# A change to a kernel

A Trainium2 kernel in raw Bass. Each change is traced through the code before it is run; then its result is given, and at the end why.

## The inputs

From the reference program:

~~~python
kernel_name = 'mk_flamingo_gated_d1_seqx_r2_793fd1'
~~~

The reference program's inputs, by name, type and shape:

~~~text
x: float32 [4, 1024, 1024]
ctx_1024: float32 [4, 1024, 512]
g_xattn: float32 [1]
g_ffn: float32 [1]
L0_xattn_in_proj_w: float32 [1024, 512]
L0_xattn_conv_w: float32 [1024, 4]
L0_xattn_conv_b: float32 [1024]
L0_xattn_x_proj_w: float32 [64, 1024]
L0_xattn_dt_proj_w: float32 [1024, 32]
L0_xattn_dt_proj_b: float32 [1024]
L0_xattn_A_log: float32 [1024, 16]
L0_xattn_D: float32 [1024]
L0_ffn_gate_w: float32 [32, 1024]
L0_ffn_gate_bias: float32 [32]
L0_ffn_w1: float32 [32, 1024, 512]
L0_ffn_w2: float32 [32, 512, 1024]
L0_ffn_w3: float32 [32, 1024, 512]
L0_ffn_shared_gate: float32 [1024, 1024]
L0_ffn_shared_up: float32 [1024, 1024]
L0_ffn_shared_down: float32 [1024, 1024]
~~~

## The kernel

This version passes the check below. Parts that the changes do not touch are left out, as marked.

~~~python
from contextlib import ExitStack
import concourse.bass as bass
from concourse import mybir
P = 128
B, L, DM = 4, 1024, 512
DI, NST, DR, DC = 1024, 16, 32, 4
H, F, FS = 1024, 512, 1024
NE, TOPK, NG, TG = 32, 4, 4, 2
CAP = 2 * (2 * 512 * TOPK // NE)
NT = B * L
SCALE, EPS = 2.0, 1e-5
ET = DI // P
KD = DM // P
KH = H // P
TT = NT // P
ST = NE * CAP // P
TPE = CAP // P
# ... lines 18 to 23 left out
TB = 32
NC = L // TB
# ... lines 26 to 28 left out
ROW = NC * NH
# ... lines 30 to 34 left out
I32 = mybir.dt.int32
# ... lines 36 to 51 left out
class Semaphores(list):
    def __init__(self, nc, ctx):
        self.nc = nc
        ctx.callback(self.give_back)
# ... lines 56 to 76 left out
def inverse_root(st, dve, y, var, tmp):
    st.then(dve.tensor_scalar(tmp[:, 0:1], var, EPS, None, ALU.add))
    st.then(dve.tensor_scalar(tmp[:, 1:2].bitcast(I32), tmp[:, 0:1].bitcast(I32), 1, None, ALU.arith_shift_right))
    st.then(dve.tensor_scalar(y.bitcast(I32), tmp[:, 1:2].bitcast(I32), -1.0, float(0x5F3759DF), ALU.mult, ALU.add))
# ... lines 81 to 84 left out
def inverse_roots(st, dve, y, var, tmp):
    st.then(dve.tensor_scalar(tmp[:, 0, :], var, EPS, None, ALU.add))
    st.then(dve.tensor_scalar(tmp[:, 1, :].bitcast(I32), tmp[:, 0, :].bitcast(I32), 1, None, ALU.arith_shift_right))
    st.then(dve.tensor_scalar(y.bitcast(I32), tmp[:, 1, :].bitcast(I32), -1.0, float(0x5F3759DF), ALU.mult, ALU.add))
# ... lines 89 to 93 left out
def mamba_inputs(nc, io, dr, ident, arena, m0, taps, early):
    with ExitStack() as ctx:
        sb = lambda name, shape, dt=F32: ctx.enter_context(nc.sbuf_tensor(name, shape, dt))
        sem = Semaphores(nc, ctx)
# ... lines 98 to 138 left out
        psX = [ctx.enter_context(nc.psum_tensor(f"psX{i}", [P, L], F32)) for i in range(2)]
        psV = ctx.enter_context(nc.psum_tensor("psV", [P, L], F32))
        psD = ctx.enter_context(nc.psum_tensor("psD", [P, HB], F32))
        psN = ctx.enter_context(nc.psum_tensor("psN", [P, HB], F32))
# ... lines 143 to 195 left out
        block = ctx.enter_context(nc.Block())
# ... lines 197 to 227 left out
        def _(sp):
# ... lines 229 to 270 left out
            def store_du(q):
                for part, ready in ((0, s_duhi), (1, s_dulo)):
                    sp.wait_ge(ready, q + 1)
                    sp.dma_start(dr["duT"][q, part].rearrange("t (k j) e -> (t k) j e", j=ET), f32(duT[du_place(q)][:, part]))\
                        .then_inc(s_dust[part][du_place(q)] if q < Q - 1 else early["du_last"], 16)
# ... lines 276 to 284 left out
            def first_matrix():
# ... lines 286 to 288 left out
                for dst_, src_ in matrix_blocks(f32(m0[:]).rearrange("p (t r) -> p t r", t=TB), dr, 0, 0):
                    sp.dma_start(dst_, src_).then_inc(early["m"], 16)
            def first_du(part):
# ... lines 292 to 294 left out
                for twin in range(2):
                    sp.dma_start(f32(taps[part * 2 * TB + twin:(part + 1) * 2 * TB:2]), dr["duT"][0, twin]).then_inc(early["du"], 16)
# ... lines 297 to 713 left out
def selective_scan(nc, io, dr, ident, arena, m0, duT, early):
    with ExitStack() as ctx:
        sb = lambda name, shape, dt=F32: ctx.enter_context(nc.sbuf_tensor(name, shape, dt))
        sem = Semaphores(nc, ctx)
# ... lines 718 to 736 left out
        aux = sb("aux", [P, ET, P])
        da = [ctx.enter_context(nc.psum_tensor(f"da{i}", [P, L], F32)) for i in range(2)]
        psb = ctx.enter_context(nc.psum_tensor("psb", [P, CP, TB, GN], F32))
        psy = ctx.enter_context(nc.psum_tensor("psy", [P, ET, P], F32))
# ... lines 741 to 763 left out
        s_gated = sem("p2_gated")
        block = ctx.enter_context(nc.Block())
# ... lines 766 to 771 left out
        def _(sp):
# ... lines 773 to 792 left out
            def load_u(i):
                if i == 0:
                    sp.wait_ge(early["du_last"], 32)
# ... lines 796 to 800 left out
            def store(i):
                sp.wait_ge(s_gated, i + 1)
                sp.dma_start(dr["gated"][i // ET].rearrange("(t p) (e c) -> e p t c", p=P, c=P)[i % ET], aux[:])\
                    .then_inc(s_gst if i < NU - 1 else early["gated"], 16)
            def first_weights():
                sp.wait_ge(s_mm, 2 * ((NU - 1) * NST + NH))
                for mat, src_ in enumerate((io["w_sg"], io["w_su"])):
                    for half in range(2):
                        w0 = (2 * mat + half) * KH * HB // 2
                        sp.dma_start(arena[:, w0:w0 + KH * HB // 2].rearrange("p (k f) -> p k f", k=KH // 2),
                                     src_[:, 0:HB].rearrange("(h k p) f -> h p k f", h=2, p=P)[half]).then_inc(early["w3"][mat][half], 16)
            def first_tokens():
                sp.wait_ge(s_mm, 2 * SETS)
                sp.wait_ge(s_gst, 16 * ET)
                for t in range(2):
                    for i, src_ in enumerate((dr["gated"], io["x"])):
                        w0 = 2 * KH * HB + (2 * i + t) * H
                        sp.dma_start(arena[:, w0:w0 + H], src_.rearrange("b (t p) h -> (b t) p h", p=P)[t]).then_inc(early["x"][t], 16)
# ... lines 819 to 888 left out
        def _(dve):
# ... lines 890 to 904 left out
            dve.wait_ge(early["du_last"], 32)
# ... lines 906 to 917 left out
        def _(pe):
            def multiply_b(k):
                i, g, r = k // NST, (k % NST) // GN, k % GN
                if g == 0:
                    if i:
                        pe.wait_ge(s_du[r], i * 64)
                    elif r == 0:
                        pe.wait_ge(early["du"], 64)
                half = k % (ET * NST) // NH
                if k == 0:
                    pe.wait_ge(early["m"], 2 * TB // BAND * 16)
# ... lines 929 to 957 left out
def shared_pass(nc, io, dr, part, slots, weights, ids, xg, ident, arena, early, wsp=None, xT=None, out=None):
    route = part == 0
    with ExitStack() as ctx:
        nm = lambda name: f"{name}_s{part}"
        sb = lambda name, shape, dt=F32: ctx.enter_context(nc.sbuf_tensor(nm(name), shape, dt))
        ps = lambda name, shape: ctx.enter_context(nc.psum_tensor(nm(name), shape, F32))
        named = Semaphores(nc, ctx)
# ... lines 965 to 967 left out
        WN = KH * HB
# ... lines 969 to 980 left out
        if route:
# ... lines 982 to 992 left out
            tok = sb("tok", [P, 2], I32)
            step = sb("token_step", [P, 1], I32)
            zero = sb("zero_table", [P, NE * CAP // P], I32)
# ... lines 996 to 1004 left out
            si = sb("si", [P, 2, TOPK], I32)
            xTf = sb("xTf", [P, 2, KH, P])
            xin = rest[:, 2 * H:4 * H].rearrange("p (r h) -> p r h", r=2)
        else:
            y = raw.rearrange("p r (k h) -> p r k h", h=H)
            si = sb("si", [P, 2, TOPK], I32)
# ... lines 1011 to 1027 left out
        if route:
# ... lines 1029 to 1037 left out
            gated = dr["gated"].rearrange("b (t p) h -> (b t) p h", p=P)
# ... lines 1039 to 1043 left out
        block = ctx.enter_context(nc.Block())
# ... lines 1045 to 1054 left out
        def _(sp):
# ... lines 1056 to 1063 left out
            if route:
                sp.wait_ge(early["gated"], 16)
            def load(t, par):
                if route:
                    sp.dma_start(xt[:, par, :], gated[t]).then_inc(s_x[par], 16)
# ... lines 1069 to 1077 left out
            def store(t, par):
                sp.wait_ge(*((s_ac, t + 1) if route else (s_sum, t * SUMS + SUMS)))
                sp.dma_start(dr["acc"][t] if route else o[t], ac[:, par, :])\
                    .then_inc(early["acc"] if route and isinstance(t, int) and t == TT - 1 else s_acst[par], 16)
# ... lines 1082 to 1090 left out
            def first_expert():
                sp.wait_ge(s_wlo, 6)
                for m, src in enumerate((io["w1"], io["w3"])):
                    for half in range(2):
                        sp.dma_start(raw[:, m, halves[half]].rearrange("p (k f) -> p k f", k=KH // 2),
                                     src[0].rearrange("(h k p) f -> h p k f", h=2, p=P)[half]).then_inc(early["w4"][m][half], 16)
# ... lines 1097 to 1122 left out
            def first_ids():
# ... lines 1124 to 1126 left out
                for r in range(2 * TPE):
                    sp.dma_start(ids[:, r:r + 1], tab[r]).then_inc(early["ids"][r], 16)
# ... lines 1129 to 1135 left out
        if route:
            @block.gpsimd
            def _(pool):
                def add_x(j, par):
                    if isinstance(j, int) and j == 0:
                        pool.wait_ge(early["x"][par], 32)
# ... lines 1142 to 1170 left out
                for t in range(TPE):
                    pool.wait_ge(early["ids"][t], 16)
                    pool.sem_inc(s_carry, 1)
                    pool.indirect_dma_start(xg[:, t, :], None, dr["xn"],
                                            bass.IndirectOffsetOnAxis(ap=ids[:, t:t + 1], axis=0),
                                            bounds_check=NT - 1, oob_is_err=False).then_inc(early["gat"][t], 16)
        else:
            @block.gpsimd
            def _(pool):
                pool.memset(y, 0.0).then_inc(s_zero, 1)
                pool.wait_ge(s_zero, 1)
                pool.wait_ge(early["ob"], 16)
# ... lines 1183 to 1195 left out
        def _(pe):
# ... lines 1197 to 1229 left out
            def pair(j):
                for par in range(2):
# ... lines 1232 to 1235 left out
                    else:
                        if known and t == 0:
                            pe.wait_ge(early["xT"], 16)
# ... lines 1239 to 1249 left out
                    if not first:
                        h_transpose(t - 1)
                    after(pe, s_h, t)
                    up(psU, 1, par, s_u)
                    if route and not last:
                        x_transpose(t + 1, 1 - par)
                    if route and last:
                        positions(t, first)
                    if route and first:
                        pe.wait_ge(s_wlo, 6)
                    if not first:
                        down(t - 1)
                    if route and not last:
                        positions(t, first)
                        pe.wait_ge(s_xhi, 4 * t + 8)
                        logits(t + 1, 1 - par)
            def h_transpose(t):
                pe.wait_ge(s_h, t + 1)
                after(pe, s_hlo, t)
                for k in range(KF):
                    mm = pe.transpose(psH[:, k, :], sg[:, k * P:(k + 1) * P], ident[:])
                mm.then_inc(s_htr, 1)
            if route:
                x_transpose(0, 0)
            turns(pe, TT // 2, pair, last=True)
            h_transpose(TT - 1)
            down(TT - 1)
        @block.scalar
        def _(act):
            def gate_tanh():
                act.wait_ge(s_c, 16 * NCONST)
                act.activation(gate[:], gate[:], ACT.Tanh).then_inc(s_tanh, 1)
                act.wait_ge(s_tanh, 1)
            def weight_head(m):
                for half in range(2):
                    act.wait_ge(early["w3"][m][half] if m < 2 else s_raw[half], 16)
                    act.activation(wsp[:, m, 0, halves[half]], raw[:, m % 2, halves[half]], ACT.Copy).then_inc(s_whi, 1)
            def x_head(t, par, j):
                act.wait_ge(s_xtr, t + 1)
                after(act, s_u, t - 1)
                after(act, s_xtst[par], j * 16)
                for hb in range(2):
                    ks = slice(4 * hb, 4 * hb + 4)
                    act.activation(xT[:, par, 0, ks, :], psX[:, hb], ACT.Copy).then_inc(s_xhi, 1)
                    act.activation(xTf[:, par, ks, :], psX[:, hb], ACT.Copy).then_inc(s_xhi, 1)
            def pair(j):
                for par in range(2):
                    t, first, second, last = split(j, par)
                    if route and not second:
                        scaled_out(t - 2, j - 1, par)
                    if route and first:
                        logit_tanh(t, first)
                    if not first:
                        h_head(t - 1)
                    act.wait_ge(s_g, t + 1)
                    after(act, s_htr, t)
                    act.activation(sg[:], psG[:], ACT.Silu).then_inc(s_sg, 1)
                    if route and not last:
                        x_head(t + 1, 1 - par, j + par)
                        logit_tanh(t + 1, False)
                    if route and last:
                        expert_head(0)
            def logit_tanh(t, first):
                act.wait_ge(s_lg, t + 1)
                if not first:
                    act.wait_ge(s_ch, (t - 1) * ROUTE + 1)
                    act.wait_ge(s_posr, t)
                act.activation(th[:], psR[:, 0:NE], ACT.Tanh, scale=0.5).then_inc(s_th, 1)
            def expert_head(m):
                act.wait_ge((s_g, s_u)[m], TT)
                for half in range(2):
                    act.wait_ge(early["w4"][m][half], 16)
                    act.activation(wsp[:, m, 0, halves[half]], raw[:, m, halves[half]], ACT.Copy).then_inc(s_whi, 1)
            def h_head(t):
                act.wait_ge(s_htr, t + 1)
                after(act, s_d, t)
                act.activation(hT[:, 0], psH[:], ACT.Copy).then_inc(s_hhi, 1)
            def scaled_out(t, j, par):
                act.wait_ge(s_d, t + 1)
                after(act, s_acst[par], j * 16)
# ... lines 1330 to 1335 stand in the diff
                weight_head(2)
            else:
                act.wait_ge(early["ob"], 16)
                gate_tanh()
            turns(act, TT // 2, pair, last=True, first=2)
            if route:
                scaled_out(TT - 2, TT // 2 - 1, 0)
            h_head(TT - 1)
            if route:
                expert_head(1)
                scaled_out(TT - 1, TT // 2 - 1, 1)
        @block.vector
        def _(dve):
            f32 = lambda ap: ap.bitcast(F32)
            def x_rest(t, par):
                for hb in range(2):
                    ks = slice(4 * hb, 4 * hb + 4)
                    dve.wait_ge(s_xhi, 4 * t + 2 * (hb + 1))
                    dve.tensor_tensor(xT[:, par, 1, ks, :], psX[:, hb], f32(xT[:, par, 0, ks, :]), ALU.subtract)\
                        .then_inc(s_xlo, 1)
            def h_rest(t):
                dve.wait_ge(s_hhi, t + 1)
                dve.tensor_tensor(hT[:, 1], psH[:], f32(hT[:, 0]), ALU.subtract).then_inc(s_hlo, 1)
            def multiply(t):
                dve.wait_ge(s_sg, t + 1)
                dve.wait_ge(s_u, t + 1)
                dve.tensor_tensor(sg[:], sg[:], psU[:], ALU.mult).then_inc(s_h, 1)
            def finish(t, j, par):
                dve.wait_ge(s_acl[par], j * 32 + 32)
                dve.wait_ge(s_y[par], j * 16 * TOPK + 16 * TOPK)
                for k in range(TOPK):
                    if k:
                        dve.wait_ge(s_sum, t * SUMS + k)
                    dve.scalar_tensor_tensor(out=ac[:, par, :], in0=y[:, par, k, :], scalar=weights[:, bass.ds(t * TOPK + k, 1)],
                                             in1=ac[:, par, :], op0=ALU.mult, op1=ALU.add).then_inc(s_sum, 1)
                dve.wait_ge(s_d, t + 1)
                dve.scalar_tensor_tensor(out=x1t[:, par, :], in0=psO[:], scalar=gate[:, 0:1], in1=x1t[:, par, :],
                                         op0=ALU.mult, op1=ALU.add).then_inc(s_half, 1)
                dve.wait_ge(s_half, t + 1)
                dve.wait_ge(s_sum, t * SUMS + TOPK)
                dve.tensor_tensor(ac[:, par, :], ac[:, par, :], x1t[:, par, :], ALU.add).then_inc(s_sum, 1)
            if not route:
                dve.wait_ge(s_tanh, 1)
            if route:
                st = Steps(dve, s_ch, ROUTE)
                ln = Steps(dve, s_ln, ROOT + 2)
            def norm(t, j, par):
                ln.start(t)
                after(dve, s_xn, t)
                dve.wait_ge(s_add, t + 1)
                dve.bn_stats(stats[:, 0:6], xt[:, par, 0:HB])
                ln.then(dve.bn_stats(stats[:, 6:12], xt[:, par, HB:H]), s_fence)
                ln.then(dve.bn_aggr(mv[:], stats[:]))
                inverse_root(ln, dve, rstd[:], mv[:, 1:2], root)
                after(dve, s_xtr, t - 1)
                after(dve, s_xnst[par], j * 16)
                dve.tensor_scalar(xn[:, par, :], xt[:, par, :], mv[:, 0:1], rstd[:], ALU.subtract,
                                  ALU.mult).then_inc(s_xn, 1)
                ln.end()
            def choose(t):
                st.start(t)
                dve.wait_ge(s_th, t + 1)
                scf = sc[:].rearrange("p g e -> p (g e)")
                st.then(dve.tensor_scalar(scores[:], th[:], 0.5, 0.5, ALU.mult, ALU.add))
                st.then(dve.tensor_tensor(scf, scores[:], bias[:], ALU.add), s_fence)
                for g in range(NG):
                    ins = dve.max(gm[:, g, :], sc[:, g, :])
                st.then(ins)
                st.then(dve.tensor_tensor(gs[:], gm[:, :, 0], gm[:, :, 1], ALU.add))
                other = gs[:].unsqueeze(1).to_broadcast([P, NG, NG])
                mine = gs[:].unsqueeze(2).to_broadcast([P, NG, NG])
                st.then(dve.tensor_tensor(gt[:], other, mine, ALU.is_gt))
                st.then(dve.tensor_tensor(eq[:], other, mine, ALU.is_equal))
                st.then(dve.tensor_tensor(eq[:], eq[:], lower[:], ALU.mult))
                st.then(dve.tensor_tensor(gt[:], gt[:], eq[:], ALU.add))
                st.then(dve.tensor_reduce(rank[:], gt[:], AX, ALU.add))
                st.then(dve.tensor_scalar(rank[:], rank[:], float(TG), None, ALU.is_lt))
                st.then(dve.tensor_tensor(sc[:], sc[:], rank[:].unsqueeze(2).to_broadcast([P, NG, EG]), ALU.mult), s_fence)
                st.then(dve.max(m8[:], scf), s_fence)
                st.then(dve.max_index(i8[:], m8[:], scf))
# ... lines 1416 to 1498 left out
def experts(nc, io, dr, ids, xg, ident, arena, early, wsp, xT):
    with ExitStack() as ctx:
        sb = lambda name, shape, dt=F32: ctx.enter_context(nc.sbuf_tensor(name, shape, dt))
        ps = lambda name, shape: ctx.enter_context(nc.psum_tensor(name, shape, F32))
        sem = Semaphores(nc, ctx)
        KF = F // P
        WN = KH * F
        IR, WR, XT = 4, 4, 4
        raw = arena[:, 0:2 * WN].rearrange("p (r w) -> p r w", r=2)
        sg = sb("sg4", [P, TPE, F])
        hT = sb("hT4", [P, TPE, 2, KF, P], F32R)
        ob = sb("ob", [P, TPE, H])
        psG = [ps(f"psG4{t}", [P, F]) for t in range(TPE)]
        psU = [ps(f"psU4{t}", [P, F]) for t in range(TPE)]
# ... lines 1513 to 1516 left out
        s_gat = [sem(f"p4_rows_gathered{i}") for i in range(TPE)]
        s_obst = [sem(f"p4_rows_stored{i}") for i in range(TPE)]
# ... lines 1519 to 1531 left out
        block = ctx.enter_context(nc.Block())
# ... lines 1533 to 1538 left out
        HEAD = 2 * TPE
# ... lines 1540 to 1544 left out
        def gathered(eng, e, t):
            if isinstance(e, int) and e == 0:
                eng.wait_ge(early["gat"][t], 16)
# ... lines 1548 to 1555 left out
        def _(sp):
            tab = dr["tab"].rearrange("(s p) o -> s p o", p=P)
            def load_ids(s, r):
                sp.dma_start(ids[:, r:r + 1], tab[s]).then_inc(s_ids[r], 16)
# ... lines 1560 to 1570 left out
            def store_rows(e, t):
                sp.wait_ge(s_oa, TPE * e + t + 1)
                sp.wait_ge(s_ob, TPE * e + t + 1)
                sp.dma_start(dr["ob"].rearrange("(s p) h -> s p h", p=P)[TPE * e + t], ob[:, t, :])\
                    .then_inc(early["ob"] if t and isinstance(e, int) and e == NE - 1 else s_obst[t], 16)
            load_matrix(0, 0, 2)
            load_matrix(1, 1, 0)
            def expert(e, j, x):
# ... lines 1579 to 1581 left out
                if not (known and e + 2 >= NE):
                    for t in range(TPE):
                        gathered(sp, e, t)
                        load_ids(TPE * (e + 2) + t, (TPE * x + t) % IR)
# ... lines 1586 to 1589 left out
                if known and e == NE - 1:
                    sp.wait_ge(s_u, TPE * NE)
                    sp.dma_start(xT[:, 0].bitcast(F32), dr["xT"][0]).then_inc(early["xT"], 16)
# ... lines 1593 to 1598 left out
        def _(pool):
            def expert(e, j, x):
                if isinstance(e, int) and e == 0:
                    return
                for t in range(TPE):
                    if isinstance(e, int) and e < 2:
                        pool.wait_ge(early["ids"][(TPE * x + t) % IR], 16)
                        pool.wait_ge(s_tr, 2 * t + 2)
                    else:
                        pool.wait_ge(s_ids[(TPE * x + t) % IR], (e // 2) * 16)
                        pool.wait_ge(s_tr, HEAD + (e - 2) * NR + X_DONE[t])
                    pool.sem_inc(s_carry, 1)
                    r = (TPE * x + t) % IR
                    pool.indirect_dma_start(xg[:, t, :], None, dr["xn"],
                                            bass.IndirectOffsetOnAxis(ap=ids[:, r:r + 1], axis=0),
# ... lines 1614 to 1616 left out
        def _(pe):
            def transpose_round(kind, t, hb, n, bank, e):
                if kind == "h":
                    pe.wait_ge(s_h, TPE * e + t + 1)
# ... lines 1621 to 1641 left out
            def gate_up(e, x, m, t, ks=range(KH)):
                if ks[0] == 0:
                    after(pe, (s_sg, s_h)[m], TPE * (e - 1) + t + 1 if not (isinstance(e, int) and e == 0) else 0)
# ... lines 1645 to 1647 left out
            def down(e, x, t, hb):
                after(pe, (s_oa, s_ob)[hb], TPE * e + t)
# ... lines 1650 to 1652 left out
            def expert(e, j, x):
# ... lines 1654 to 1658 left out
                for t in range(TPE):
# ... lines 1660 to 1684 left out
        def _(act):
            def head(kind, t, n, bank, dst, e):
# ... lines 1687 to 1689 left out
                elif e is not None:
                    act.wait_ge(s_u, TPE * e + t + 1)
                act.activation(dst[:, 0], psT[bank][:], ACT.Copy).then_inc(s_thi, 1)
            def matrix_head(e, x, m):
# ... lines 1694 to 1696 left out
                else:
                    after(act, (s_g, s_u)[m - 1], TPE * e if not (isinstance(e, int) and e < 1) else 0)
# ... lines 1699 to 1705 left out
            def silu(e, t):
                act.wait_ge(s_g, TPE * e + t + 1)
# ... lines 1708 to 1719 left out
                out_half(e, 0)
                split(e, head, "h", 1, 0)
                if last:
                    matrix_head(e + 1, x + 1, 2)
                split(e, head, "x", 0, 1)
                out_half(e, 1)
                split(e, head, "x", 1, 0)
                split(e, head, "x", 1, 1)
            act.wait_ge(early["acc"], 16)
            for n in range(HEAD):
                head("x", n // 2, n, n % 2, xT[:, n // 2, :, 4 * (n % 2):4 * (n % 2) + 4, :], None)
            turns(act, NE // XT, four(expert), last=True)
        @block.vector
        def _(dve):
            def rest(kind, t, n, bank, dst, e):
                dve.wait_ge(s_thi, n + 1)
                dve.tensor_tensor(dst[:, 1], psT[bank][:], f32(dst[:, 0]), ALU.subtract).then_inc(s_tlo, 1)
            def matrix_rest(e, x, m, half):
                c, slot = (3 * x + m) % 2, (3 * x + m) % WR
                dve.wait_ge(s_whi, 2 * (3 * e + m) + half + 1 - DONE)
                dve.tensor_tensor(wsp[slot][:, 1, halves[half]], raw[:, c, halves[half]], f32(wsp[slot][:, 0, halves[half]]),
                                  ALU.subtract).then_inc(s_wlo, 1)
            def multiply(e, t):
                dve.wait_ge(s_sg, TPE * e + t + 1)
                dve.wait_ge(s_u, TPE * e + t + 1)
                dve.tensor_tensor(sg[:, t, :], sg[:, t, :], psU[t][:], ALU.mult).then_inc(s_h, 1)
            def out_half(e, t):
                dve.wait_ge(s_d, 4 * e + 2 * t + 2)
                after(dve, s_obst[t], e * 16)
                dve.tensor_copy(ob[:, t, HB:H], psO[1][:]).then_inc(s_ob, 1)
            def expert(e, j, x):
                last = isinstance(e, int) and e == NE - 1
                for half in range(2):
                    matrix_rest(e, x, 2, half)
                for half in range(2):
                    matrix_rest(e + 1, x + 1, 0, half)
                matrix_rest(e + 1, x + 1, 1, 0)
                multiply(e, 0)
                matrix_rest(e + 1, x + 1, 1, 1)
                split(e, rest, "h", 0, 0)
                multiply(e, 1)
                split(e, rest, "x", 0, 0)
                split(e, rest, "h", 1, 0)
                if last:
                    for half in range(2):
                        matrix_rest(e + 1, x + 1, 2, half)
                out_half(e, 0)
                split(e, rest, "x", 0, 1)
                split(e, rest, "x", 1, 0)
                out_half(e, 1)
                split(e, rest, "x", 1, 1)
            for n in range(HEAD):
                rest("x", n // 2, n, n % 2, xT[:, n // 2, :, 4 * (n % 2):4 * (n % 2) + 4, :], None)
            turns(dve, NE // XT, four(expert), last=True)
def program(nc, io, out):
    assert FS == 2 * HB
    dt = lambda name, shape, t=F32: nc.dram_tensor(name, shape, t, kind="Internal").ap()
    dr = {k: dt("scratch_" + k, s) for k, s in dict(
        a=(ET, P, NST + 1), x1=(TT, P, H), gated=(B, L, H), u=(B * ET, P, L), dl=(B * ET, P, L), szT=(B * ET, P, ET, P),
        c=(B, NST, L), xn=(NT, H), acc=(TT, P, H), ob=(NE * CAP, H)).items()}
    dr["duT"] = dt("scratch_duT", (B * ET, 2, TB, NC, P))
    dr["bT"] = dt("scratch_bT", (B, 2, 2, TB * SKEW))
    dr["xT"] = dt("scratch_xT", (TT, P, 2, KH, P))
    dr["tab"] = dt("scratch_tab", (NE * CAP, 1), I32)
    WN = KH * HB
    with ExitStack() as ctx:
        sem = Semaphores(nc, ctx)
        ident = ctx.enter_context(nc.sbuf_tensor("ident", [P, P], F32))
        with nc.sbuf_tensor("m_first", [P, TB * ROW], F32R) as m0, nc.sbuf_tensor("du_taps", [P, NC, P], F32R) as taps:
            pass
        with nc.sbuf_tensor("raw_place", [P, 2 * WN], F32), nc.sbuf_tensor("xT_place", [P, 2, 2, KH, P], F32R) as xT:
            pass
        arena = ctx.enter_context(nc.sbuf_tensor("arena", [P, 2 * WN + 4 * H], F32))[:]
        early = dict(m=sem("early_matrix"), du=sem("early_du"), x=[sem(f"early_tokens{i}") for i in range(2)],
                     w3=[[sem(f"early_shared{i}_half{half}") for half in range(2)] for i in range(2)],
                     w4=[[sem(f"early_expert{i}_half{half}") for half in range(2)] for i in range(2)], xT=sem("early_transposed"),
                     ids=[sem(f"early_ids{i}") for i in range(2 * TPE)], gat=[sem(f"early_rows{i}") for i in range(TPE)],
                     du_last=sem("last_du_stored"), gated=sem("last_gated_stored"), acc=sem("last_acc_stored"),
                     ob=sem("last_rows_stored"))
        mamba_inputs(nc, io, dr, ident, arena, m0, taps, early)
# ... lines 1800 to 1806 stand in the diff
        fourth = ctx.enter_context(nc.sbuf_tensor("wsp_fourth", [P, 2, WN], F32R))
        experts(nc, io, dr, ids, xg, ident, arena, early, [wsp[:, 0], wsp[:, 1], wsp[:, 2], fourth[:]], xT)
        shared_pass(nc, io, dr, 1, slots, weights, ids, xg, ident, arena, early, wsp, xT, out)
def kernel(x, ctx_1024, g_xattn, g_ffn, L0_xattn_in_proj_w, L0_xattn_conv_w, L0_xattn_conv_b, L0_xattn_x_proj_w,
           L0_xattn_dt_proj_w, L0_xattn_dt_proj_b, L0_xattn_A_log, L0_xattn_D, L0_ffn_gate_w, L0_ffn_gate_bias,
           L0_ffn_w1, L0_ffn_w2, L0_ffn_w3, L0_ffn_shared_gate, L0_ffn_shared_up, L0_ffn_shared_down):
    import numpy as np
    import concourse.bacc as bacc
    from concourse.bass_utils import run_bass_kernel_spmd
    per_tile = lambda v: np.ascontiguousarray(np.asarray(v).reshape(-1, P).T)
    t = lambda v: np.ascontiguousarray(np.asarray(v).T)
    arrays = dict(
        x=np.asarray(x), ctxT=np.ascontiguousarray(np.asarray(ctx_1024).transpose(0, 2, 1)),
        w_in=t(L0_xattn_in_proj_w), w_x=t(L0_xattn_x_proj_w), w_dt=t(L0_xattn_dt_proj_w),
        conv_w=np.asarray(L0_xattn_conv_w), conv_b=per_tile(L0_xattn_conv_b), dt_b=per_tile(L0_xattn_dt_proj_b),
        a_log_d=np.concatenate([np.asarray(L0_xattn_A_log), np.asarray(L0_xattn_D)[:, None]], 1), g_x=np.asarray(g_xattn), g_f=np.asarray(g_ffn),
        ident=np.eye(P, dtype=np.float32), tri=np.triu(np.ones((P, P), np.float32), 1),
        iota=np.arange(NE, dtype=np.float32), lower=np.tril(np.ones((NG, NG), np.float32), -1).reshape(-1),
        tok=(np.arange(P)[:, None] + P * np.arange(2)[None, :]).astype(np.int32), gate_w=t(L0_ffn_gate_w),
        gate_b=np.asarray(L0_ffn_gate_bias), w1=np.asarray(L0_ffn_w1), w2=np.asarray(L0_ffn_w2), w3=np.asarray(L0_ffn_w3),
        w_sg=np.asarray(L0_ffn_shared_gate), w_su=np.asarray(L0_ffn_shared_up), w_sd=np.asarray(L0_ffn_shared_down))
    nc = bacc.Bacc("TRN2", target_bir_lowering=False, num_devices=1)
    io = {k: nc.dram_tensor("in_" + k, a.shape, mybir.dt.from_np(a.dtype), kind="ExternalInput").ap()
          for k, a in arrays.items()}
    out = nc.dram_tensor("out", (B, L, H), F32, kind="ExternalOutput").ap()
    program(nc, io, out)
    r = run_bass_kernel_spmd(nc, [{"in_" + k: a for k, a in arrays.items()}], core_ids=[0])
    return r.results[0]["out"]
~~~

## The check

Each version is built for the chip and then run in the instruction-level simulator with its race detector on. The run must end, and the outputs must be finite and agree with the reference within bounds. A version can fail by a data race, a semaphore race, a deadlock, NaN or inf, wrong values, a read of memory that it has not written, or a refusal by the build. The simulator fills memory that was never written with NaN and refuses most reads of bytes that still belong to an earlier tile. The race detector takes semaphore waits and drains, with what follows from them, as order. Queue order serves between TensorE's matmuls and transposes, except in the row-tile case below; on another engine it does not order a compute instruction's write after an earlier compute instruction's read, whatever the distance. It also counts as data races, when nothing orders them, two engines on one PSUM bank and 32-partition quadrant, reads included; two matmuls from different row tiles of one tiling mode into one bank and quadrant; and two Pool instructions in which different Q7 cores both read or both write the same 16 partitions, the cores being counted from each operand's start partition. A wait on an engine's compute instruction covers its earlier compute instructions. Most reads of SBUF or PSUM bytes last written under another tensor's name are refused, padding included.

## Change 1, to the kernel above

~~~diff
--- before.py
+++ after.py
@@ -1330,6 +1330,7 @@
                 act.activation(ac[:, par, :], psO[:], ACT.Copy, scale=gate[:, 0:1]).then_inc(s_ac, 1)
             if route:
                 weight_head(0)
+                act.wait_ge(early["gated"], 16)
                 x_head(0, 0, 0)
                 weight_head(1)
                 gate_tanh()
@@ -1800,7 +1801,7 @@
         selective_scan(nc, io, dr, ident, arena, m0, taps, early)
         slots = ctx.enter_context(nc.sbuf_tensor("slots", [P, TT * TOPK], I32))
         weights = ctx.enter_context(nc.sbuf_tensor("weights", [P, TT * TOPK], F32))
-        ids = ctx.enter_context(nc.sbuf_tensor("ids", [P, 2 * TPE], I32))
+        ids = ctx.enter_context(nc.sbuf_tensor("ids", [P, 2 * P], I32))
         xg = ctx.enter_context(nc.sbuf_tensor("xg", [P, TPE, H], F32))
         wsp = ctx.enter_context(nc.sbuf_tensor("wsp", [P, 3, 2, WN], F32R))
         shared_pass(nc, io, dr, 0, slots, weights, ids, xg, ident, arena, early, wsp)
~~~

### Trace

1. Hunk by hunk.
 - Hunk 1: in the route part's ACT stream, `act.wait_ge(early["gated"], 16)` goes between `weight_head(0)` and `x_head(0, 0, 0)`. It touches one semaphore and no data.
 - Hunk 2: `ids` goes from `[P, 2 * TPE]` to `[P, 2 * P]`, I32. It touches SBUF space, the row pitch of `ids` and the addresses of tensors allocated after it.

2. Can the new wait be left unmet? The setter is `.then_inc(s_gst if i < NU - 1 else early["gated"], 16)`. Trips 0 and a middle one raise `s_gst`; only i = NU-1 raises `early["gated"]`, by 16. That store is issued in the scan's block and waits only on `s_gated`. In the route part SP already has `sp.wait_ge(early["gated"], 16)`. Nothing ACT does later feeds the store, so no cycle arises.

3. Can partial increments meet it? A DMA's full 16 means that all data has landed, as the Trainium skill states under DMA bandwidth and descriptors. One DMA adds to this semaphore, so 16 has one meaning, and `early` belongs to `program`'s own `Semaphores`, which outlives the passes. No printed line clears it.

4. Neighbours on ACT: before it, `weight_head(0)` waits on `early["w3"][0][half]`; after it, `x_head` waits `s_xtr` at 1. First tokens need only `early["x"]`, whose early loads wait `s_gst` at 16*ET, so the wait can delay ACT but removes no order. Hunk 1 closes.

5. Accesses to `ids`. TPE = 256/128 = 2, so columns 0..3 were the whole tensor. Writers: `ids[:, r:r + 1]` for r = 0..3 in `first_ids`, and `load_ids` at `(TPE * x + t) % IR` with IR = 4. Readers: `ids[:, t:t + 1]` for t = 0, 1, and `ids[:, r:r + 1]`. Trip e=1, x=1 uses columns 2, 3; a middle trip with x=2 uses 0, 1; the last x=3 uses 2, 3. Columns 4..255 are read by no printed line. Each index operand keeps one element per partition, so only the pitch changes.

6. Does the space still suffice? `ids` grows from 16 to 256*4 = 1024 bytes, by 1008. The Trainium skill on SBUF gives 224 - 16 = about 208 KiB usable, about 212,800 bytes. HB = FS/2 = 512 and WN = 8*512 = 4096. Long-lived bytes per partition before the change: `ident` 512, `arena` (8192+4096)*4 = 49152, `slots` 512, `weights` 512, `ids` 16, `xg` 8192, `wsp` 3*2*4096*4 = 98304. Sum 157200.

7. Experts, with `wsp_fourth` 32768: 189968. Added are `sg4` 4096, `hT4` 8192 and `ob` 8192: 210448. The operand `xT` comes from the place overlapping the arena's tail, so it adds none. After the change: 211456, about 1,400 bytes below the limit. The printed tensors fit here.

8. Second shared pass, with `wsp_fourth` still held, because its context is `program`'s: 189968 again. This pass uses `ac[:, par, :]` and `x1t[:, par, :]`, each two rows of H, 8192 bytes; `sg` 2048; `hT` with two parts of 4*128, 4096. `y` lies in `raw`, and `xT` fills the 4*H tail, so neither `ac` nor `x1t` can sit in the arena. If both are tensors of their own the sum is 212496, plus `si` 32 and `gate` 4: 212532. That left about 300 bytes before the change. After it: 213540, about 700 above the limit.

9. Is that placement certain? The allocations of `ac`, `x1t`, `sg` and `hT` are in left-out lines. `xg` has the shape `[P, 2, H]` and is passed to this pass, so `x1t` could be laid over it; then the sum would be about 8 KiB lower and fit. The printed lines do not decide it.

10. First shared pass, without `wsp_fourth`: 157200 plus `xT` 16384, `xTf` 8192, `xn` 8192, `ac` 8192, `sg` 2048, `hT` 4096 gives 204304 under like assumptions, plus `zero` 256 and small routing tables. Several KiB remain for left-out names; the total cannot be finished.

11. Weighing: the wait is closed by the single 16-step of the last gated store, and no index reaches the new columns. The live risk is the 1008 bytes, against about 300 spare in the second shared pass if its row buffers are separate. An overflow would be met at allocation, before any run. The forecast is a refusal for space, with real doubt over the hidden placement.

Verdict before the run: the build refuses it (chance of passing: 42 in 100).

### Result

The version passed the check. It also gave the right result on a Trainium2 chip.

## Why change 1 passed

A near version failed with a data race:

~~~text
RaceCondition: Single-core race (core 0)
WRITE(xTf_s0) without proper synchronization with prior op READ(aux) that updates last_gated_stored to 16, but this WRITE only waited on last_gated_stored >= 0. The prior op is SDMA packets on HWDGE queue of SP (qSPDynamicHW) engines 0,1,2,3,4,5,6,7,8,9,10,11,12,13,14,15 (#1081 on engine 0).
Prior Instruction I-5290 :  SP DMACopy wait:S[p2_gated]>=32 out=[dt.float32@scratch_gated_set+3146624:[[1024, 128], [131072, 8], [1, 128]]] in=[dt.float32@aux_set:[[1024, 128], [128, 8], [1, 128]]] queue=qSPDynamicHW mode=Copy oob_is_err=True cce_op=AluOpType.bypass single_packet=False ant_dge_precooked=True  update:S[last_gated_stored]+=16
[cut]
~~~

From that version to this one:

~~~diff
--- before.py
+++ after.py
@@ -1331,4 +1331,5 @@
             if route:
                 weight_head(0)
+                act.wait_ge(early["gated"], 16)
                 x_head(0, 0, 0)
                 weight_head(1)
~~~

The place where this could most easily break is memory reuse across passes. The scan's last `gated` store reads `aux` on an SP queue while the next pass already writes into SBUF. That store raises `early["gated"]` by 16 only when its data has landed.

The near version's message names the pair: READ(aux) by I-5290, and a WRITE(xTf_s0) that "only waited on last_gated_stored >= 0". `aux` was given back when `selective_scan` ended, so `xTf_s0` evidently lies over its bytes. Likely the larger `ids` moved `xTf` there; no unenlarged layout is printed. The writer of `xTf` is ACT, in `act.activation(xTf[:, par, ks, :], psX[:, hb], ACT.Copy)`, first called by `x_head(0, 0, 0)`.

The rule, from the message and the stated check: a compute engine's write over bytes that a DMA still reads must be ordered after that DMA by waits or drains and what follows from them, such as a wait on that DMA's semaphore. The DMA skill page adds that only the full 16 means all data has landed. `act.wait_ge(early["gated"], 16)` just before that call gives ACT that order. SP's own wait on the same semaphore orders SP's queue, and the message shows it did not cover ACT's write.

Space also held, since the build accepted 1008 more bytes in `ids`. The chip run was right too.

The trace in hindsight. Steps 8 and 11 went wrong; the sums of step 7 and the doubt of step 9 hold. Step 8 assumed that `x1t` is a tensor of its own beside `ac`: "If both are tensors of their own the sum is 212496". Step 9 admitted that the printed lines do not decide it, yet step 11 made it the forecast. With `si`, `gate` and the added 1008 bytes it became 213540, which was about 700 bytes over only on the unproved placement; the build fitted.

Step 4 judged the added wait only as something that might delay ACT, and never asked what it protects. Step 5 looked at the columns of `ids` but not at the tensors its growth moves, though step 1 had listed those addresses. The printed code shows the link: `aux` is allocated in the scan's `ExitStack`, the store reads `aux[:]` and raises `early["gated"]`, and `xTf = sb("xTf", ...)` is allocated after it and written by ACT right after the new wait. That pairing pointed to reuse of `aux`, which the wait covers.

To carry over. When a change enlarges an SBUF tensor that outlives a pass, and adds a semaphore wait elsewhere, check which later tensors move onto bytes an earlier pass's DMA still reads, and whether each engine writing them is ordered after that DMA's full 16, by its own wait or through another engine that waited.
